# A change to a kernel

A Trainium2 kernel in Tile for eight cores. Each change is traced through the code before it is run; then its result is given, and at the end why.

## The reference

~~~python
import numpy as np
import jax
import jax.numpy as jnp
def _softmax(x, axis=-1):
    return jax.nn.softmax(x, axis=axis)
def _gelu(x):
    return jax.nn.gelu(x, approximate=True)
def _silu(x):
    return jax.nn.silu(x)
def _sigmoid(x):
    return jax.nn.sigmoid(x)
def _layernorm(x, axis=-1, eps=1e-05):
    m = jnp.mean(x, axis=axis, keepdims=True)
    v = jnp.var(x, axis=axis, keepdims=True)
    return (x - m) / jnp.sqrt(v + eps)
def _scatter_add(tgt, idx, src, axis=0):
    return tgt.at[idx].add(src)
def _segment_sum(src, seg, n):
    return jax.ops.segment_sum(src, seg, n)
kernel_name = 'mk_recurrent_d1_jaxref_r2_e02a45'
def setup_float32(seed: int=0):
    np.random.seed(seed)
    _w = jnp.asarray
    def _L0_attn_setup():
        import jax, jax.numpy as jnp
        import numpy as np
        TTT_LR = 0.01
        LN_EPS = 1e-05
        key = jax.random.key(0)
        ks = jax.random.split(key, 4)
        B, S, D, DS = (4, 1024, 512, 64)
        sc = 1.0 / np.sqrt(D).astype(np.float32)
        return {'x': jax.random.normal(ks[0], (B, S, D), dtype=jnp.float32), 'Wk': jax.random.normal(ks[1], (DS, D), dtype=jnp.float32) * sc, 'bk': jnp.zeros((DS,), jnp.float32), 'Wv': jax.random.normal(ks[2], (D, D), dtype=jnp.float32) * sc, 'bv': jnp.zeros((D,), jnp.float32), 'Wq': jax.random.normal(ks[3], (DS, D), dtype=jnp.float32) * sc, 'bq': jnp.zeros((DS,), jnp.float32), 'gamma': jnp.ones((D,), jnp.float32), 'beta': jnp.zeros((D,), jnp.float32)}
    _L0_attn_in = _L0_attn_setup()
    def _L0_ffn_setup():
        import jax, jax.numpy as jnp
        import numpy as np
        DIM = 512
        def _reference_tuple_inner(x, W_r, W_k, W_v, mu_r, mu_k):
            B, T, C = x.shape
            x_prev = jnp.concatenate([jnp.zeros((B, 1, C), x.dtype), x[:, :-1, :]], axis=1)
            xr = mu_r * x + (1.0 - mu_r) * x_prev
            xk = mu_k * x + (1.0 - mu_k) * x_prev
            r = jax.nn.sigmoid(jnp.einsum('btc,dc->btd', xr, W_r))
            k = jnp.einsum('btc,dc->btd', xk, W_k)
            k_act = jnp.square(jax.nn.relu(k))
            out = r * jnp.einsum('btc,dc->btd', k_act, W_v)
            new_state = x[:, -1, :]
            return (out, new_state)
        key = jax.random.key(0)
        ks = jax.random.split(key, 6)
        B, T, C = (8, 1024, DIM)
        x = jax.random.normal(ks[0], (B, T, C), dtype=jnp.float32)
        s = 1.0 / np.sqrt(C)
        W_r = jax.random.uniform(ks[1], (C, C), jnp.float32, -s, s)
        W_k = jax.random.uniform(ks[2], (C, C), jnp.float32, -s, s)
        W_v = jax.random.uniform(ks[3], (C, C), jnp.float32, -s, s)
        mu_r = jax.random.uniform(ks[4], (C,), jnp.float32)
        mu_k = jax.random.uniform(ks[5], (C,), jnp.float32)
        return {'x': x, 'W_r': W_r, 'W_k': W_k, 'W_v': W_v, 'mu_r': mu_r, 'mu_k': mu_k}
    _L0_ffn_in = _L0_ffn_setup()
    _d = {'L0_attn_x': _L0_attn_in['x'], 'L0_attn_Wk': _L0_attn_in['Wk'], 'L0_attn_bk': _L0_attn_in['bk'], 'L0_attn_Wv': _L0_attn_in['Wv'], 'L0_attn_bv': _L0_attn_in['bv'], 'L0_attn_Wq': _L0_attn_in['Wq'], 'L0_attn_bq': _L0_attn_in['bq'], 'L0_attn_gamma': _L0_attn_in['gamma'], 'L0_attn_beta': _L0_attn_in['beta'], 'L0_ffn_W_r': _L0_ffn_in['W_r'], 'L0_ffn_W_k': _L0_ffn_in['W_k'], 'L0_ffn_W_v': _L0_ffn_in['W_v'], 'L0_ffn_mu_r': _L0_ffn_in['mu_r'], 'L0_ffn_mu_k': _L0_ffn_in['mu_k']}
    _x0 = _d['L0_attn_x']
    _d['L0_attn_x'] = jax.random.normal(jax.random.fold_in(jax.random.key(0), 1), (2, 4096, 512), dtype=_x0.dtype)
    del _x0
    return _d
def reference_float32(L0_attn_x, L0_attn_Wk, L0_attn_bk, L0_attn_Wv, L0_attn_bv, L0_attn_Wq, L0_attn_bq, L0_attn_gamma, L0_attn_beta, L0_ffn_W_r, L0_ffn_W_k, L0_ffn_W_v, L0_ffn_mu_r, L0_ffn_mu_k):
    def _L0_attn_ref(x, Wk, bk, Wv, bv, Wq, bq, gamma, beta):
        import jax, jax.numpy as jnp
        import numpy as np
        TTT_LR = 0.01
        LN_EPS = 1e-05
        B, S, D = x.shape
        DS = Wk.shape[0]
        mu = jnp.mean(x, axis=-1, keepdims=True)
        var = jnp.mean((x - mu) ** 2, axis=-1, keepdims=True)
        h = (x - mu) * jax.lax.rsqrt(var + LN_EPS) * gamma + beta
        keys = jnp.einsum('bsd,ed->bse', h, Wk) + bk
        values = jnp.einsum('bsd,ed->bse', h, Wv) + bv
        queries = jnp.einsum('bsd,ed->bse', h, Wq) + bq
        def step(W, qkv):
            q_t, k_t, v_t = qkv
            y_t = jnp.einsum('bds,bs->bd', W, q_t)
            pred = jnp.einsum('bds,bs->bd', W, k_t)
            err = pred - v_t
            W = W - TTT_LR * err[:, :, None] * k_t[:, None, :]
            return (W, y_t)
        W0 = jnp.zeros((B, D, DS), x.dtype)
        qs = jnp.swapaxes(queries, 0, 1)
        ks_ = jnp.swapaxes(keys, 0, 1)
        vs = jnp.swapaxes(values, 0, 1)
        _, ys = jax.lax.scan(step, W0, (qs, ks_, vs))
        y = jnp.swapaxes(ys, 0, 1)
        return x + y
    def _L0_ffn_ref(x, W_r, W_k, W_v, mu_r, mu_k):
        import jax, jax.numpy as jnp
        import numpy as np
        DIM = 512
        def _reference_tuple_inner(x, W_r, W_k, W_v, mu_r, mu_k):
            B, T, C = x.shape
            x_prev = jnp.concatenate([jnp.zeros((B, 1, C), x.dtype), x[:, :-1, :]], axis=1)
            xr = mu_r * x + (1.0 - mu_r) * x_prev
            xk = mu_k * x + (1.0 - mu_k) * x_prev
            r = jax.nn.sigmoid(jnp.einsum('btc,dc->btd', xr, W_r))
            k = jnp.einsum('btc,dc->btd', xk, W_k)
            k_act = jnp.square(jax.nn.relu(k))
            out = r * jnp.einsum('btc,dc->btd', k_act, W_v)
            new_state = x[:, -1, :]
            return (out, new_state)
        return _reference_tuple_inner(x, W_r, W_k, W_v, mu_r, mu_k)[0]
    x = L0_attn_x
    xn = _layernorm(x, axis=-1)
    s = _L0_attn_ref(xn, L0_attn_Wk, L0_attn_bk, L0_attn_Wv, L0_attn_bv, L0_attn_Wq, L0_attn_bq, L0_attn_gamma, L0_attn_beta)
    g = _silu(_L0_ffn_ref(xn, L0_ffn_W_r, L0_ffn_W_k, L0_ffn_W_v, L0_ffn_mu_r, L0_ffn_mu_k))
    x = x + s * g
    return x
_drawn_inputs = setup_float32
def setup_float32(seed=0):
    import zlib
    import numpy as np
    out = dict(_drawn_inputs(seed))
    spreads = {'L0_attn_bk': (0.0, 0.1),
     'L0_attn_bv': (0.0, 0.8),
     'L0_attn_bq': (0.0, 0.465),
     'L0_attn_gamma': (1.0, 0.2),
     'L0_attn_beta': (0.0, 0.1)}
    factors = {'L0_ffn_mu_r': 2.817}
    for name, (base, spread) in spreads.items():
        noise = np.random.default_rng([zlib.crc32(name.encode()), seed]).standard_normal(out[name].shape)
        drawn = base * np.exp(spread * noise) if base else spread * noise
        out[name] = jnp.asarray(drawn.astype(out[name].dtype))
    for name, factor in factors.items():
        out[name] = (out[name] * factor).astype(out[name].dtype)
    return out
def setup_inputs():
    return {k: jnp.asarray(v).astype(jnp.bfloat16) for k, v in setup_float32(0).items()}
def reference(**inputs):
    out = reference_float32(**{k: v.astype(jnp.float32) for k, v in inputs.items()})
    return jax.tree.map(lambda v: v.astype(jnp.bfloat16), out)
~~~

## The kernel

This version passes the check below. Lines that stand in the diff are not repeated here, as marked.

~~~python
# ... lines 1 to 3 stand in the diff
from concourse.kernels.custom_comms.operand import get_peer_info
GROUPS = [list(range(8))]
ALU = mybir.AluOpType
ACT = mybir.ActivationFunctionType
BF = mybir.dt.bfloat16
F32 = mybir.dt.float32
LR = 0.01
# ... lines 11 to 35 stand in the diff
        for r in range(8):
            t[k, r] = (r // 4 == k // 4) and (r % 4 < k % 4)
        t[k, 8] = k % 4 != 0
    return t
def kernel(tc, ins, outs):
    nc = tc.nc
    x, out = ins["L0_attn_x"], outs[0]
    V, S, P, T = nc.vector, nc.scalar, nc.gpsimd, nc.tensor
    xf = x[:, :, :].flatten_outer_dims()
# ... lines 45 to 133 stand in the diff
            V.bn_aggr(mv[:, i, :], bs[:])
            if i % 2:
# ... lines 136 to 294 stand in the diff
        xnh = wk.tile([1, 512], BF, name="xnh")
        flag = wk.tile([1, 1], BF, name="flag")
# ... lines 297 to 302 stand in the diff
        ph = big()
# ... lines 304 to 324 stand in the diff
                pk = big()
                for cb in range(4):
                    T.matmul(pk[:], wkT[:, cb, 128 * d:128 * d + 128], xk[:, cb, hs], start=cb == 0, stop=cb == 3)
# ... lines 328 to 364 stand in the diff
~~~

## The check

Each version is built for the chip and then run in the instruction-level simulator with its race detector on. The run must end, and the outputs must be finite and agree with the reference within bounds. A version can fail by a data race, a semaphore race, a deadlock, NaN or inf, wrong values, a read of memory that it has not written, or a refusal by the build. The simulator fills memory that was never written with NaN and refuses most reads of bytes that still belong to an earlier tile. Tile gives a tile its slot at its first write; tiles of one tag take their slots in the order in which the code first writes them, while other ready work may be reordered; a deadlock over slots is found when the kernel is built. The race detector takes semaphore waits and drains, with what follows from them, as order. Queue order serves between TensorE's matmuls and transposes, except in the row-tile case below; on another engine it does not order a compute instruction's write after an earlier compute instruction's read, whatever the distance. It also counts as data races, when nothing orders them, two engines on one PSUM bank and 32-partition quadrant, reads included; two matmuls from different row tiles of one tiling mode into one bank and quadrant; and two Pool instructions in which different Q7 cores both read or both write the same 16 partitions, the cores being counted from each operand's start partition. A wait on an engine's compute instruction covers its earlier compute instructions. Most reads of SBUF or PSUM bytes last written under another tensor's name are refused, padding included.

## Change 1, to the kernel above

~~~diff
--- before.py
+++ after.py
@@ -1,3 +1,5 @@
+from contextlib import ExitStack
+import ml_dtypes
 import numpy as np
 from concourse import mybir, bass
 from concourse.libnrt import ArmIdentity, logical_to_physical_core_id
@@ -11,25 +13,31 @@
 EPS = 1e-5
 NT = 8
 def input_shard_spec():
-    return {}
+    c8 = ("core_a", "core_b", "hbm")
+    return {
+        "L0_attn_Wv": (c8, None),
+        "L0_attn_bv": (c8,),
+        "L0_ffn_W_k": (c8, None),
+        "L0_ffn_W_r": (c8, None),
+        "L0_ffn_W_v": (c8, None),
+    }
 def core(arm, r):
     base = arm.logical - arm.logical % 8
     return ArmIdentity(logical_to_physical_core_id(base + r, arm.node_id_4), n=128).pa
 def const_table():
-    t = np.zeros((128, 128 + 256 + 5 * 64 + 128), np.float32)
+    t = np.zeros((128, 832), np.float32)
     i = np.arange(128)[:, None]
     j = np.arange(128)[None, :]
     t[:, 0:128] = i == j
     t[:, 128:256] = i < j
-    t[:, 256:384] = i < j
     r = np.arange(128)[:, None] % 64
     c = np.arange(64)[None, :]
-    for l in range(1, 6):
+    t[:, 256:320] = r == c
+    for l in range(6):
         b = 1 << l
-        t[:, 384 + 64 * (l - 1):384 + 64 * l] = -1.0 * ((r // (2 * b) == c // (2 * b)) & (r // b % 2 == 1) & (c // b % 2 == 0))
-    t[:, 704:768] = -1.0 * ((r // 2 == c // 2) & (r % 2 == 1) & (c % 2 == 0))
-    t[:, 768:832] = -1.0 * ((r // 2 == c // 2) & (r % 2 == 0) & (c % 2 == 1))
-    return t
+        t[:, 320 + 64 * l:384 + 64 * l] = -1.0 * ((r // (2 * b) == c // (2 * b)) & (r // b % 2 == 1) & (c // b % 2 == 0))
+    t[:, 704:768] = -1.0 * ((r // 2 == c // 2) & (r % 2 == 0) & (c % 2 == 1))
+    return t.astype(ml_dtypes.bfloat16)
 def core_table():
     t = np.zeros((8, 16), np.float32)
     for k in range(8):
@@ -45,89 +53,203 @@
     of = out[:, :, :].flatten_outer_dims()
     ctab = nc.inline_tensor(const_table(), name="ctab")
     ktab = nc.inline_tensor(core_table(), name="ktab")
-    from contextlib import ExitStack
+    lo, hi = slice(0, 64), slice(64, 128)
     with ExitStack() as st:
         cp = st.enter_context(tc.sbuf_pool(name="cp", bufs=1))
         wk = st.enter_context(tc.sbuf_pool(name="wk", bufs=2))
         ps = st.enter_context(tc.psum_pool(name="ps", bufs=1))
-        def big(name="pw"):
-            return ps.tile([128, 512], F32, name=name, tag="pw", bufs=3)
-        def dps(name="pd"):
-            return ps.tile([128, 512], F32, name=name, tag="pd", bufs=3)
-        def tps(name="pt"):
-            return ps.tile([128, 1024], BF, name=name, tag="pt", bufs=2)
+        def big():
+            return ps.tile([128, 512], F32, name="pw", tag="pw", bufs=3)
+        def dps():
+            return ps.tile([128, 512], F32, name="pd", tag="pd", bufs=3)
+        def tps():
+            return ps.tile([128, 1024], BF, name="pt", tag="pt", bufs=2)
+        def sb(name, shape, dt=BF):
+            return cp.tile(shape, dt, name=name)
+        wvx = sb("wvx", [128, 8, 384])
+        wx = sb("wx", [128, 8, 768])
+        ev = sb("ev", [128, 8, 576])
+        every = [sb(f"every{i}", [128, 7, 512]) for i in range(NT)]
+        cc = st.enter_context(tc.collective(replica_groups=GROUPS, shared_outs=[wvx[:], wx[:], ev[:]] + [e[:] for e in every], sems=3 + NT))
         pid = nc.sync.partition_id()
-        wkq = cp.tile([128, 512], BF, name="wkq")
-        nc.scalar.dma_start(out=wkq[0:64, :], in_=ins["L0_attn_Wk"][:, :])
-        nc.scalar.dma_start(out=wkq[64:128, :], in_=ins["L0_attn_Wq"][:, :])
-        ct = cp.tile([128, 832], F32, name="ct")
-        nc.scalar.dma_start(out=ct[:], in_=ctab[:, :])
-        par = cp.tile([16, 128], BF, name="par")
-        for k, n in enumerate(["L0_attn_gamma", "L0_attn_beta", "L0_ffn_mu_r", "L0_ffn_mu_k"]):
-            nc.scalar.dma_start(out=par[4 * k:4 * k + 4, :], in_=ins[n][:].rearrange("(a b) -> a b", a=4))
-        brow = cp.tile([1, 640], BF, name="brow")
-        nc.scalar.dma_start(out=brow[:, 0:64], in_=ins["L0_attn_bk"][:].unsqueeze(0))
-        nc.scalar.dma_start(out=brow[:, 64:128], in_=ins["L0_attn_bq"][:].unsqueeze(0))
-        nc.scalar.dma_start(out=brow[:, 128:640], in_=ins["L0_attn_bv"][:].unsqueeze(0))
-        xt = cp.tile([128, NT, 512], BF, name="xt")
+        xt = sb("xt", [128, NT, 512])
         for i in range(0, NT, 2):
             nc.sync.dma_start(out=xt[:, i:i + 2, :], in_=xf[bass.ds(pid * 1024 + i * 128, 256), :].rearrange("(i p) c -> p i c", p=128))
-        km = cp.tile([128, 16], F32, name="km")
+        wkq = sb("wkq", [128, 512])
+        wa = sb("wa", [128, 2, 512])
+        ct = sb("ct", [128, 832])
+        par = sb("par", [16, 128])
+        brow = sb("brow", [1, 192])
+        nc.scalar.dma_start(out=ct[:, 0:128], in_=ctab[:, 0:128])
+        nc.scalar.dma_start(out=wa[lo, 0, :], in_=ins["L0_attn_Wv"][:, :])
+        nc.scalar.dma_start(out=wa[hi, 0, :], in_=ins["L0_ffn_W_k"][:, :])
+        for k, n in enumerate(["L0_attn_gamma", "L0_attn_beta", "L0_ffn_mu_r", "L0_ffn_mu_k"]):
+            P.dma_start(out=par[4 * k:4 * k + 4, :], in_=ins[n][:].rearrange("(a b) -> a b", a=4))
+        P.dma_start(out=brow[:, 0:64], in_=ins["L0_attn_bq"][:].unsqueeze(0))
+        P.dma_start(out=brow[:, 64:128], in_=ins["L0_attn_bk"][:].unsqueeze(0))
+        P.dma_start(out=brow[:, 128:192], in_=ins["L0_attn_bv"][:].unsqueeze(0))
+        nc.scalar.dma_start(out=wkq[lo, :], in_=ins["L0_attn_Wq"][:, :])
+        nc.scalar.dma_start(out=wkq[hi, :], in_=ins["L0_attn_Wk"][:, :])
+        nc.scalar.dma_start(out=wa[lo, 1, :], in_=ins["L0_ffn_W_r"][:, :])
+        nc.scalar.dma_start(out=wa[hi, 1, :], in_=ins["L0_ffn_W_v"][:, :])
+        nc.scalar.dma_start(out=ct[:, 128:832], in_=ctab[:, 128:832])
+        km = sb("km", [128, 16], F32)
         nc.sync.dma_start(out=km[:], in_=ktab[bass.ds(pid, 1), :].partition_broadcast(128))
-        xh = cp.tile([1, 512], BF, name="xh")
+        xh = sb("xh", [1, 512])
         halo_row = nc.s_assert_within(pid * 1024 + 1023 - (pid > 0) * 1024, 0, 8191)
         nc.sync.dma_start(out=xh[:], in_=xf[bass.ds(halo_row, 1), :])
-        wnat = {}
-        for n in ["L0_attn_Wv", "L0_ffn_W_k", "L0_ffn_W_r", "L0_ffn_W_v"]:
-            w = cp.tile([128, 4, 512], BF, name="nat" + n, tag="nat", bufs=2)
-            nc.scalar.dma_start(out=w[:], in_=ins[n][:, :].rearrange("(e p) c -> p e c", p=128))
-            wnat[n] = w
-        eps = cp.tile([128, 1], F32, name="eps")
+        eps = sb("eps", [128, 1], F32)
         V.memset(eps[:], EPS)
-        ident = cp.tile([128, 128], BF, name="ident")
-        V.tensor_copy(ident[:], ct[:, 0:128])
-        mup = ct[:, 128:384]
-        pp = tps("pt")
+        warm = sb("warm", [128, 1], F32)
+        S.activation(warm[:], eps[:], ACT.Sqrt)
+        ident = ct[:, 0:128]
+        ones = sb("ones", [1, 128])
+        V.memset(ones[:], 1.0)
+        xn = sb("xn", [128, NT, 512])
+        mv = sb("mv", [128, NT, 2], F32)
+        rstd = sb("rstd", [128, NT], F32)
+        nmr = sb("nmr", [128, NT], F32)
+        r2 = sb("r2", [128, NT], F32)
+        xnT = sb("xnT", [128, 4, 1 + 1024])
+        kq = sb("kq", [128, NT, 128])
+        kqi = sb("kqi", [128, NT, 320])
+        nr = sb("nr", [128, NT, 320])
+        tt = sb("tt", [128, 2, NT, 64])
+        tf = sb("tf", [128, NT, 128])
+        z = sb("z", [128, NT, 192])
+        qa = sb("qa", [128, NT, 192])
+        ss = sb("ss", [128, NT, 512])
+        ah = sb("ah", [128, NT, 128])
+        pay = sb("pay", [128, 576])
+        vt = sb("vt", [128, NT, 512])
+        P.memset(kqi[lo, :, 0:256], 0.0)
+        pp = tps()
         T.transpose(pp[:, 0:16], par[:], ident[0:16, 0:16])
-        prm = cp.tile([128, 16], F32, name="prm")
+        prm = sb("prm", [128, 16], F32)
         V.tensor_copy(prm[:], pp[:, 0:16])
-        betab = cp.tile([128, 4, 128], BF, name="betab")
+        betab = sb("betab", [128, 4, 128])
         V.tensor_copy(betab[:], prm[:, 4:8].unsqueeze(2).to_broadcast([128, 4, 128]))
-        ones = cp.tile([1, 128], BF, name="ones")
-        V.memset(ones[:], 1.0)
-        wkqT = cp.tile([128, 4, 128], BF, name="wkqT")
-        pk = tps("pt")
-        for cb in range(4):
-            T.transpose(pk[:, 128 * cb:128 * cb + 128], wkq[:, 128 * cb:128 * cb + 128], ident[:])
-        S.copy(wkqT[:], pk[:, 0:512].rearrange("p (a b) -> p a b", a=4))
-        wkqg = cp.tile([128, 4, 128], BF, name="wkqg")
-        for cb in range(4):
-            V.tensor_scalar(wkqg[:, cb, :], wkqT[:, cb, :], prm[:, cb:cb + 1], None, ALU.mult)
-        pb = dps("pd")
+        pv1 = sb("pv1", [128, 384])
+        pv2 = sb("pv2", [128, 3, 4, 64])
+        wvp = sb("wvp", [128, 4, 64])
+        pt = tps()
+        for cb in range(4):
+            T.transpose(pt[:, 128 * cb:128 * cb + 128], wa[:, 0, 128 * cb:128 * cb + 128], ident)
+        pta = pt[:, 0:512].rearrange("p (c w j) -> p c w j", c=4, w=2)
+        S.copy(wvp[:], pta[:, :, 0, :])
+        V.tensor_tensor(pv1[:, 0:256].rearrange("p (c j) -> p c j", c=4), pta[:, :, 0, :], prm[:, 0:4].unsqueeze(2).to_broadcast([128, 4, 64]), ALU.mult)
+        S.copy(pv2[:, 0], pta[:, :, 1, :])
+        pb = dps()
+        for cb in range(4):
+            T.matmul(pb[:, 0:64], betab[:, cb, :], wvp[:, cb, :], start=cb == 0, stop=False)
+        T.matmul(pb[:, 0:64], ones[:], brow[:, 128:192], start=False, stop=True)
+        V.tensor_copy(pv1[:, 256:384].bitcast(F32), pb[:, 0:64])
+        inc1 = cc.remote_dma_broadcast_einops(wvx[:], pv1[:], remote_sem=cc.sems[0], repeat="R p f -> S p R f")
+        cc.wait_inc(cc.sems[0], inc1, acquire=[wvx[:]])
+        wkqT = sb("wkqT", [128, 4, 128])
+        wkqg = sb("wkqg", [128, 4, 128])
+        pk = tps()
+        for cb in range(4):
+            T.transpose(pk[:, 128 * cb:128 * cb + 128], wkq[:, 128 * cb:128 * cb + 128], ident)
+        pka = pk[:, 0:512].rearrange("p (a b) -> p a b", a=4)
+        S.copy(wkqT[:], pka)
+        V.tensor_tensor(wkqg[:], pka, prm[:, 0:4].unsqueeze(2).to_broadcast([128, 4, 128]), ALU.mult)
+        pb = dps()
         for cb in range(4):
             T.matmul(pb[:, 0:128], betab[:, cb, :], wkqT[:, cb, :], start=cb == 0, stop=False)
         T.matmul(pb[:, 0:128], ones[:], brow[:, 0:128], start=False, stop=True)
-        bkq = cp.tile([128, 128], F32, name="bkq")
+        bkq = sb("bkq", [128, 128], F32)
         V.tensor_copy(bkq[:], pb[:, 0:128])
-        xn = cp.tile([128, NT, 512], BF, name="xn")
-        mv = cp.tile([128, NT, 2], F32, name="mv")
-        rstd = cp.tile([128, NT], F32, name="rstd")
-        r2 = cp.tile([128, NT], F32, name="r2")
-        xnT = cp.tile([128, 4, 1 + 1024], BF, name="xnT", tag="xnT", bufs=1)
-        kq = cp.tile([128, NT, 128], BF, name="kq")
-        kqi = cp.tile([64, NT, 320], BF, name="kqi")
-        V.tensor_copy(kqi[:, :, 256:320], ct[0:64, 0:64].unsqueeze(1).to_broadcast([64, NT, 64]))
-        nr = cp.tile([128, NT, 320], BF, name="nr")
-        tt = cp.tile([128, 2, NT, 64], BF, name="tt")
-        def wtrans(n, dst):
-            w = wnat[n]
-            for c2 in range(2):
-                pt = tps("pt")
-                for cc in range(2):
-                    cb = 2 * c2 + cc
-                    for e in range(4):
-                        T.transpose(pt[:, 512 * cc + 128 * e:512 * cc + 128 * e + 128], w[:, e, 128 * cb:128 * cb + 128], ident[:])
-                S.copy(dst[:, 2 * c2:2 * c2 + 2, :], pt[:].rearrange("p (a b) -> p a b", a=2))
+        pt = tps()
+        for cb in range(4):
+            T.transpose(pt[:, 128 * cb:128 * cb + 128], wa[:, 1, 128 * cb:128 * cb + 128], ident)
+        S.copy(pv2[:, 1:3].rearrange("p w c j -> p c w j"), pt[:, 0:512].rearrange("p (c w j) -> p c w j", c=4, w=2))
+        inc2 = cc.remote_dma_broadcast_einops(wx[:], pv2[:].rearrange("p w c j -> p (w c j)"), remote_sem=cc.sems[1], repeat="R p f -> S p R f")
+        cc.wait_inc(cc.sems[1], inc2, acquire=[wx[:]])
+        wx5 = wx[:].rearrange("p r (w c j) -> p w c r j", w=3, c=4)
+        wkT = sb("wkT", [128, 4, 512])
+        for cb in range(4):
+            P.tensor_copy(wkT[:, cb, :].rearrange("p (r j) -> p r j", r=8), wx5[:, 0, cb])
+        wv4 = wvx[:, :, 0:256].rearrange("p r (c j) -> p c r j", c=4)
+        bv = wvx[:, :, 256:384].bitcast(F32)
+        def chunk_front(h):
+            hs = slice(4 * h, 4 * h + 4)
+            pq = dps()
+            for k in range(4 * h, 4 * h + 4):
+                for cb in range(4):
+                    T.matmul(pq[:, 128 * (k % 4):128 * (k % 4) + 128], xnT[:, cb, 1 + 128 * k:129 + 128 * k], wkqg[:, cb, :], start=cb == 0, stop=cb == 3)
+            for k in range(4 * h, 4 * h + 4):
+                V.scalar_tensor_tensor(kq[:, k, :], pq[:, 128 * (k % 4):128 * (k % 4) + 128], r2[:, k:k + 1], bkq[:], ALU.mult, ALU.add)
+            pt = tps()
+            for k in range(4):
+                T.transpose(pt[:, 128 * k:128 * k + 128], kq[:, 4 * h + k, :], ident)
+            ptr = pt[:, 0:512].rearrange("p (a b) -> p a b", a=4)
+            S.copy(kqi[hi, hs, 0:128], ptr[hi])
+            V.tensor_copy(kqi[hi, hs, 128:256], ptr[lo])
+            P.tensor_scalar(nr[:, hs, 256:320], kq[:, hs, 64:128], LR, None, ALU.mult)
+            pc = dps()
+            for k in range(4 * h, 4 * h + 4):
+                for u in range(2):
+                    a = slice(64 * u, 64 * u + 64)
+                    T.matmul(pc[a, 64 * (k % 4):64 * (k % 4) + 64], kqi[hi, k, a], kqi[hi, k, a], start=True, stop=True)
+            for s in range(2):
+                t0 = wk.tile([128, 4, 64], BF, name="t0")
+                m = ct[:, 320:384] if s == 0 else ct[:, 704:768]
+                V.scalar_tensor_tensor(t0[:], pc[:, 0:256].rearrange("p (a b) -> p a b", a=4), LR, m.unsqueeze(1).to_broadcast([128, 4, 64]), ALU.mult, ALU.mult)
+                V.tensor_tensor(tt[:, s, hs], t0[:], ct[:, 256:320].unsqueeze(1).to_broadcast([128, 4, 64]), ALU.add)
+            for k2 in range(4 * h, 4 * h + 4, 2):
+                pg = dps()
+                for k in (k2, k2 + 1):
+                    T.matmul(pg[:, 256 * (k % 2):256 * (k % 2) + 256], kqi[:, k, 0:128], kqi[:, k, 0:256], start=True, stop=True)
+                V.scalar_tensor_tensor(nr[:, k2:k2 + 2, 0:256], pg[:].rearrange("p (a b) -> p a b", a=2), LR,
+                                       mu2[:].unsqueeze(1).to_broadcast([128, 2, 256]), ALU.mult, ALU.mult)
+        def level(h, l):
+            hs = slice(4 * h, 4 * h + 4)
+            ks = range(4 * h, 4 * h + 4)
+            pf = dps()
+            for k in ks:
+                for u in range(2):
+                    a = slice(64 * u, 64 * u + 64)
+                    T.matmul(pf[a, 64 * (k % 4):64 * (k % 4) + 64], nr[a, k, a], tt[a, 0, k, :], start=True, stop=True)
+            fn = wk.tile([128, 4, 64], BF, name="fn")
+            V.tensor_tensor(fn[:], pf[:, 0:256].rearrange("p (a b) -> p a b", a=4),
+                            ct[:, 320 + 64 * l:384 + 64 * l].unsqueeze(1).to_broadcast([128, 4, 64]), ALU.mult)
+            pu = dps()
+            for k in ks:
+                for u in range(2):
+                    a = slice(64 * u, 64 * u + 64)
+                    T.matmul(pu[a, 64 * (k % 4):64 * (k % 4) + 64], tt[a, 1, k, :], fn[a, k % 4, :], start=True, stop=True)
+            for k in ks:
+                for u in range(2):
+                    a = slice(64 * u, 64 * u + 64)
+                    T.matmul(pu[a, 256 + 64 * (k % 4):320 + 64 * (k % 4)], fn[a, k % 4, :], tt[a, 1, k, :], start=True, stop=True)
+            V.tensor_tensor(tt[:, :, hs], pu[:].rearrange("p (s a b) -> p s a b", s=2, a=4), tt[:, :, hs], ALU.add)
+        def merge(h):
+            hs = slice(4 * h, 4 * h + 4)
+            ks = range(4 * h, 4 * h + 4)
+            pf = dps()
+            for k in ks:
+                T.matmul(pf[hi, 64 * (k % 4):64 * (k % 4) + 64], nr[lo, k, hi], tt[lo, 0, k, :], start=True, stop=True)
+            fm = wk.tile([128, 4, 64], BF, name="fm")
+            S.mul(fm[hi], pf[hi, 0:256].rearrange("p (a b) -> p a b", a=4), -1.0)
+            S.copy(tf[lo, hs, lo], tt[lo, 0, hs])
+            S.copy(tf[hi, hs, hi], tt[hi, 0, hs])
+            pu = dps()
+            for k in ks:
+                T.matmul(pu[hi, 64 * (k % 4):64 * (k % 4) + 64], tt[hi, 1, k, :], fm[hi, k % 4, :], start=True, stop=True)
+            V.tensor_copy(tf[hi, hs, lo], pu[hi, 0:256].rearrange("p (a b) -> p a b", a=4))
+            for k2 in range(4 * h, 4 * h + 4, 2):
+                pz = dps()
+                for k in (k2, k2 + 1):
+                    T.matmul(pz[:, 192 * (k % 2):192 * (k % 2) + 192], tf[:, k, :], nr[:, k, 128:320], start=True, stop=True)
+                S.copy(z[:, k2:k2 + 2, :], pz[:, 0:384].rearrange("p (a b) -> p a b", a=2))
+            for k2 in range(4 * h, 4 * h + 4, 2):
+                pz = dps()
+                for k in (k2, k2 + 1):
+                    T.matmul(pz[:, 192 * (k % 2):192 * (k % 2) + 192], kq[:, k, :], z[:, k, :], start=True, stop=True)
+                V.tensor_tensor(qa[hi, k2:k2 + 2, :], kqi[hi, k2:k2 + 2, 128:320], pz[hi, 0:384].rearrange("p (a b) -> p a b", a=2), ALU.subtract)
+        mu2 = sb("mu2", [128, 256])
+        V.tensor_copy(mu2[:].rearrange("p (a b) -> p a b", a=2), ct[:, 128:256].unsqueeze(1).to_broadcast([128, 2, 128]))
         for i in range(NT):
             bs = wk.tile([128, 6], F32, name="bs")
             V.bn_stats(bs[:], xt[:, i, :])
@@ -136,159 +258,85 @@
                 a = slice(i - 1, i + 1)
                 S.activation(rstd[:, a], mv[:, a, 1], ACT.Sqrt, bias=eps[:])
                 V.reciprocal(rstd[:, a], rstd[:, a])
-                v2 = wk.tile([128, 2], F32, name="v2")
+                V.scalar_tensor_tensor(nmr[:, a], mv[:, a, 0], -1.0, rstd[:, a], ALU.mult, ALU.mult)
+                pt = tps()
+                for k in (i - 1, i):
+                    if k % 2:
+                        V.tensor_scalar(xn[:, k, :], xt[:, k, :], mv[:, k, 0:1], rstd[:, k:k + 1], ALU.subtract, ALU.mult)
+                    else:
+                        S.activation(xn[:, k, :], xt[:, k, :], ACT.Identity, bias=nmr[:, k:k + 1], scale=rstd[:, k:k + 1])
+                    for cb in range(4):
+                        o = 256 * cb + 128 * (k % 2)
+                        T.transpose(pt[:, o:o + 128], xn[:, k, 128 * cb:128 * cb + 128], ident)
+                S.copy(xnT[:, :, 1 + 128 * (i - 1):1 + 128 * (i + 1)], pt[:].rearrange("p (a b) -> p a b", a=4))
+            if i % 4 == 3:
+                a = slice(i - 3, i + 1)
+                v2 = wk.tile([128, 4], F32, name="v2")
                 V.tensor_tensor(v2[:], rstd[:, a], rstd[:, a], ALU.mult)
                 V.tensor_tensor(v2[:], v2[:], mv[:, a, 1], ALU.mult)
                 S.activation(r2[:, a], v2[:], ACT.Sqrt, bias=eps[:])
                 V.reciprocal(r2[:, a], r2[:, a])
-                pt = tps("pt")
-                for k in (i - 1, i):
-                    V.tensor_scalar(xn[:, k, :], xt[:, k, :], mv[:, k, 0:1], rstd[:, k:k + 1], ALU.subtract, ALU.mult)
-                    for cb in range(4):
-                        o = 256 * cb + 128 * (k % 2)
-                        T.transpose(pt[:, o:o + 128], xn[:, k, 128 * cb:128 * cb + 128], ident[:])
-                S.copy(xnT[:, :, 1 + 128 * (i - 1):1 + 128 * (i + 1)], pt[:].rearrange("p (a b) -> p a b", a=4))
-            if i % 4 == 3:
-                h = i // 4
-                pq = dps("pd")
-                for k in range(4 * h, 4 * h + 4):
-                    for cb in range(4):
-                        T.matmul(pq[:, 128 * (k % 4):128 * (k % 4) + 128], xnT[:, cb, 1 + 128 * k:129 + 128 * k], wkqg[:, cb, :], start=cb == 0, stop=cb == 3)
-                for k in range(4 * h, 4 * h + 4):
-                    V.scalar_tensor_tensor(kq[:, k, :], pq[:, 128 * (k % 4):128 * (k % 4) + 128], r2[:, k:k + 1], bkq[:], ALU.mult, ALU.add)
-                hs = slice(4 * h, 4 * h + 4)
-                P.tensor_scalar(nr[:, hs, 256:320], kq[:, hs, 0:64], LR, None, ALU.mult)
-                pt = tps("pt")
-                for k in range(4 * h, 4 * h + 4):
-                    for s in range(2):
-                        o = 256 * (k % 4) + 128 * s
-                        T.transpose(pt[0:64, o:o + 128], kq[:, k, 64 * s:64 * s + 64], ident[:])
-                S.copy(kqi[:, hs, 0:256], pt[0:64, :].rearrange("p (a b) -> p a b", a=4))
-                for k2 in range(4 * h, 4 * h + 4, 2):
-                    pg = dps("pd")
-                    for k in (k2, k2 + 1):
-                        T.matmul(pg[:, 256 * (k % 2):256 * (k % 2) + 256], kqi[:, k, 0:128], kqi[:, k, 0:256], start=True, stop=True)
-                    V.scalar_tensor_tensor(nr[:, k2:k2 + 2, 0:256], pg[:].rearrange("p (a b) -> p a b", a=2), LR,
-                                           mup.unsqueeze(1).to_broadcast([128, 2, 256]), ALU.mult, ALU.mult)
-        pc = dps("pd")
-        for k in range(NT):
-            for u in range(2):
-                a = slice(64 * u, 64 * u + 64)
-                T.matmul(pc[a, 64 * k:64 * k + 64], kqi[:, k, a], kqi[:, k, a], start=True, stop=True)
-        for s in range(2):
-            t0 = wk.tile([128, NT, 64], BF, name="t0")
-            V.scalar_tensor_tensor(t0[:], pc[:].rearrange("p (a b) -> p a b", a=NT), LR,
-                                   ct[:, 704 + 64 * s:768 + 64 * s].unsqueeze(1).to_broadcast([128, NT, 64]), ALU.mult, ALU.mult)
-            for u in range(2):
-                a = slice(64 * u, 64 * u + 64)
-                V.tensor_tensor(tt[a, s], t0[a], ct[a, 64 * u:64 * u + 64].unsqueeze(1).to_broadcast([64, NT, 64]), ALU.add)
+                chunk_front(i // 4)
+        V.tensor_copy(kqi[hi, :, 256:320], ct[hi, 256:320].unsqueeze(1).to_broadcast([64, NT, 64]))
+        P.memset(tf[lo, :, hi], 0.0)
+        P.memset(qa[lo], 0.0)
+        P.memset(ss[lo], 0.0)
+        P.memset(ss[hi, 0, :], 0.0)
+        P.memset(ah[:], 0.0)
         for l in range(1, 6):
-            pf = dps("pd")
-            for k in range(NT):
-                for u in range(2):
-                    a = slice(64 * u, 64 * u + 64)
-                    T.matmul(pf[a, 64 * k:64 * k + 64], nr[a, k, a], tt[a, 0, k, :], start=True, stop=True)
-            fn = wk.tile([128, NT, 64], BF, name="fn")
-            V.tensor_tensor(fn[:], pf[:].rearrange("p (a b) -> p a b", a=NT),
-                            ct[:, 384 + 64 * (l - 1):384 + 64 * l].unsqueeze(1).to_broadcast([128, NT, 64]), ALU.mult)
-            pu = [dps("pd"), dps("pd")]
-            for k in range(NT):
-                for u in range(2):
-                    a = slice(64 * u, 64 * u + 64)
-                    T.matmul(pu[0][a, 64 * k:64 * k + 64], tt[a, 1, k, :], fn[a, k, :], start=True, stop=True)
-            for k in range(NT):
-                for u in range(2):
-                    a = slice(64 * u, 64 * u + 64)
-                    T.matmul(pu[1][a, 64 * k:64 * k + 64], fn[a, k, :], tt[a, 1, k, :], start=True, stop=True)
-            for s in range(2):
-                V.tensor_tensor(tt[:, s], pu[s][:].rearrange("p (a b) -> p a b", a=NT), tt[:, s], ALU.add)
-        tf = cp.tile([128, NT, 128], BF, name="tf")
-        P.memset(tf[0:64, :, 64:128], 0.0)
-        lo, hi = slice(0, 64), slice(64, 128)
-        pf = dps("pd")
-        for k in range(NT):
-            T.matmul(pf[hi, 64 * k:64 * k + 64], nr[lo, k, hi], tt[lo, 0, k, :], start=True, stop=True)
-        fm = wk.tile([128, NT, 64], BF, name="fm")
-        S.mul(fm[hi], pf[hi, :].rearrange("p (a b) -> p a b", a=NT), -1.0)
-        P.tensor_copy(tf[lo, :, lo], tt[lo, 0])
-        P.tensor_copy(tf[hi, :, hi], tt[hi, 0])
-        pu = dps("pd")
-        for k in range(NT):
-            T.matmul(pu[hi, 64 * k:64 * k + 64], tt[hi, 1, k, :], fm[hi, k, :], start=True, stop=True)
-        V.tensor_copy(tf[hi, :, lo], pu[hi, :].rearrange("p (a b) -> p a b", a=NT))
-        z = cp.tile([128, NT, 192], BF, name="z")
-        qa = cp.tile([64, NT, 192], BF, name="qa")
-        for k2 in range(0, NT, 2):
-            pz = dps("pd")
-            for k in (k2, k2 + 1):
-                T.matmul(pz[:, 192 * (k % 2):192 * (k % 2) + 192], tf[:, k, :], nr[:, k, 128:320], start=True, stop=True)
-            S.copy(z[:, k2:k2 + 2, :], pz[:, 0:384].rearrange("p (a b) -> p a b", a=2))
-        for k2 in range(0, NT, 2):
-            pz = dps("pd")
-            for k in (k2, k2 + 1):
-                T.matmul(pz[0:64, 192 * (k % 2):192 * (k % 2) + 192], kq[:, k, 0:64], z[:, k, :], start=True, stop=True)
-            V.tensor_tensor(qa[:, k2:k2 + 2, :], kqi[:, k2:k2 + 2, 128:320], pz[0:64, 0:384].rearrange("p (a b) -> p a b", a=2), ALU.subtract)
-        wvT = cp.tile([128, 4, 512], BF, name="wvT", tag="wvT", bufs=1)
-        wtrans("L0_attn_Wv", wvT)
-        wvg = cp.tile([128, 4, 512], BF, name="wvg")
-        for cb in range(4):
-            P.tensor_scalar(wvg[:, cb, :], wvT[:, cb, :], prm[:, cb:cb + 1], None, ALU.mult)
-        pb = big()
-        for cb in range(4):
-            T.matmul(pb[:], betab[:, cb, :], wvT[:, cb, :], start=cb == 0, stop=False)
-        T.matmul(pb[:], ones[:], brow[:, 128:640], start=False, stop=True)
-        bv = cp.tile([128, 512], F32, name="bv")
-        V.tensor_copy(bv[:], pb[:])
-        vt = cp.tile([128, NT, 512], BF, name="vt")
-        for i in range(NT):
+            level(0, l)
+            level(1, l)
+        merge(0)
+        merge(1)
+        def vproj(i):
             pv = big()
             for cb in range(4):
-                T.matmul(pv[:], xnT[:, cb, 1 + 128 * i:129 + 128 * i], wvg[:, cb, :], start=cb == 0, stop=cb == 3)
-            V.scalar_tensor_tensor(vt[:, i, :], pv[:], r2[:, i:i + 1], bv[:], ALU.mult, ALU.add)
-        sh = cp.tile([64, NT, 512], BF, name="sh")
-        ah = cp.tile([64, NT, 64], BF, name="ah")
-        pay = cp.tile([64, 576], BF, name="pay")
-        ev = cp.tile([64, 8, 576], BF, name="ev")
-        every = [cp.tile([128, 7, 512], BF, name=f"every{i}") for i in range(NT)]
-        id64 = ident[0:64, 0:64]
-        cc = st.enter_context(tc.collective(replica_groups=GROUPS, shared_outs=[ev[:]] + [e[:] for e in every], sems=1 + NT))
+                T.matmul(pv[:], xnT[:, cb, 1 + 128 * i:129 + 128 * i], wv4[:, cb], start=cb == 0, stop=cb == 3)
+            V.scalar_tensor_tensor(vt[:, i, :].rearrange("p (r j) -> p r j", r=8), pv[:].rearrange("p (r j) -> p r j", r=8), r2[:, i:i + 1], bv, ALU.mult, ALU.add)
+        for i in range(NT):
+            vproj(i)
+        V.tensor_copy(ah[hi, 0, lo], ct[hi, 256:320])
         for c in range(NT):
-            pc_ = dps("pd")
-            T.matmul(pc_[0:64, :], z[:, c, 128:192], vt[:, c, :], start=True, stop=c == 0)
+            pc_ = dps()
+            T.matmul(pc_[:], z[:, c, 64:192], vt[:, c, :], start=True, stop=c == 0)
             if c:
-                T.matmul(pc_[0:64, :], qa[:, c, 128:192], sh[:, c, :], start=False, stop=True)
-            S.copy(sh[:, c + 1, :] if c < 7 else pay[:, 64:576], pc_[0:64, :])
-            pa = dps("pd")
+                T.matmul(pc_[:], qa[:, c, 64:192], ss[:, c, :], start=False, stop=True)
+            S.copy(ss[hi, c + 1, :] if c < 7 else pay[hi, 64:576], pc_[hi, :])
+            pa = dps()
             if c < 7:
-                T.matmul(pa[0:64, 0:64], qa[:, c, 128:192], ah[:, c, :] if c else id64, start=True, stop=True)
-                V.tensor_copy(ah[:, c + 1, :], pa[0:64, 0:64])
+                T.matmul(pa[:, 0:64], qa[:, c, 64:192], ah[:, c, lo], start=True, stop=True)
+                V.tensor_copy(ah[hi, c + 1, lo], pa[hi, 0:64])
             else:
-                T.matmul(pa[0:64, 0:64], ah[:, c, :], qa[:, c, 128:192], start=True, stop=True)
-                V.tensor_tensor(pay[:, 0:64], pa[0:64, 0:64], ct[0:64, 0:64], ALU.subtract)
-        inc = cc.remote_dma_broadcast_einops(ev[:], pay[:], remote_sem=cc.sems[0], repeat="R p f -> S p R f")
-        cc.wait_inc(cc.sems[0], inc, acquire=[ev[:]])
-        qat = cp.tile([64, NT, 128], BF, name="qat")
+                T.matmul(pa[hi, 0:64], ah[hi, c, lo], qa[hi, c, 128:192], start=True, stop=True)
+                V.tensor_tensor(pay[hi, 0:64], pa[hi, 0:64], ct[hi, 256:320], ALU.subtract)
+        inc = cc.remote_dma_broadcast_einops(ev[hi], pay[hi], remote_sem=cc.sems[2], repeat="R p f -> S p R f")
+        cc.wait_inc(cc.sems[2], inc, acquire=[ev[hi]])
+        mi = sb("mi", [128, 8, 64])
+        V.tensor_tensor(mi[hi], ct[hi, 256:320].unsqueeze(1).to_broadcast([64, 8, 64]), km[hi, 0:8].unsqueeze(2).to_broadcast([64, 8, 64]), ALU.mult)
         for k4 in range(2):
-            pz = dps("pd")
+            pz = dps()
             for k in range(4 * k4, 4 * k4 + 4):
-                T.matmul(pz[0:64, 128 * (k % 4):128 * (k % 4) + 128], ah[:, k, :] if k else id64, qa[:, k, 0:128], start=True, stop=True)
-            S.copy(qat[:, 4 * k4:4 * k4 + 4, :], pz[0:64, :].rearrange("p (a b) -> p a b", a=4))
-        mi = cp.tile([64, 8, 64], BF, name="mi")
-        for r in range(8):
-            P.tensor_scalar(mi[:, r, :], id64, km[0:64, r:r + 1], None, ALU.mult)
-        ea = cp.tile([64, 8, 64], BF, name="ea")
-        V.tensor_tensor(ea[:], ev[:, :, 0:64], km[0:64, 0:8].unsqueeze(2).to_broadcast([64, 8, 64]), ALU.mult)
-        es = cp.tile([64, 4, 64], BF, name="es")
-        V.tensor_tensor(es[:], ea[:, 0:4], ea[:, 4:8], ALU.add)
-        sin = [cp.tile([64, 512], BF, name=f"sin{i}") for i in range(3)]
+                T.matmul(pz[:, 128 * (k % 4):128 * (k % 4) + 128], ah[:, k, :], qa[:, k, 0:128], start=True, stop=True)
+            S.copy(qa[lo, 4 * k4:4 * k4 + 4, 0:128], pz[lo, :].rearrange("p (a b) -> p a b", a=4))
+        ea = sb("ea", [128, 8, 64])
+        V.tensor_tensor(ea[hi], ev[hi, :, 0:64], km[hi, 0:8].unsqueeze(2).to_broadcast([64, 8, 64]), ALU.mult)
+        es = sb("es", [128, 4, 64])
+        V.tensor_tensor(es[hi], ea[hi, 0:4], ea[hi, 4:8], ALU.add)
+        sin = [sb(f"sin{i}", [128, 512]) for i in range(2)]
         for i in range(3):
-            pi = dps("pd")
-            T.matmul(pi[0:64, :], mi[:, i, :], ev[:, i, 64:576], start=True, stop=False)
-            T.matmul(pi[0:64, :], mi[:, 4 + i, :], ev[:, 4 + i, 64:576], start=False, stop=i == 0)
+            pi = dps()
+            o = pi[hi, :] if i < 2 else pi[lo, :]
+            T.matmul(o, mi[hi, i, :], ev[hi, i, 64:576], start=True, stop=False)
+            T.matmul(o, mi[hi, 4 + i, :], ev[hi, 4 + i, 64:576], start=False, stop=i == 0)
             if i:
-                T.matmul(pi[0:64, :], id64, sin[i - 1][:], start=False, stop=False)
-                T.matmul(pi[0:64, :], es[:, i, :], sin[i - 1][:], start=False, stop=True)
-            V.tensor_copy(sin[i][:], pi[0:64, :])
+                T.matmul(o, ct[hi, 256:320], sin[i - 1][hi], start=False, stop=False)
+                T.matmul(o, es[hi, i, :], sin[i - 1][hi], start=False, stop=True)
+            if i < 2:
+                V.tensor_copy(sin[i][hi], o)
+            else:
+                V.tensor_copy(ss[lo, 0, :], o)
+                for c in range(1, NT):
+                    V.tensor_copy(ss[lo, c, :], ss[lo, 0, :])
         bsh = wk.tile([1, 6], F32, name="bsh")
         mvh = wk.tile([1, 2], F32, name="mvh")
         rh = wk.tile([1, 1], F32, name="rh")
@@ -297,6 +345,7 @@
         V.bn_stats(bsh[:], xh[:])
         V.bn_aggr(mvh[:], bsh[:])
         S.activation(rh[:], mvh[:, 1:2], ACT.Sqrt, bias=eps[0:1])
+        S.activation(warm[0:1, :], rh[:], ACT.Silu)
         V.reciprocal(rh[:], rh[:])
         V.tensor_scalar(xnh[:], xh[:], mvh[:, 0:1], rh[:], ALU.subtract, ALU.mult)
         V.tensor_copy(flag[:], km[0:1, 8:9])
@@ -304,21 +353,16 @@
         for cb in range(4):
             T.matmul(ph[:, cb:cb + 1], xnh[:, 128 * cb:128 * cb + 128], flag[:], start=True, stop=True)
         V.tensor_copy(xnT[:, :, 0:1], ph[:, 0:4].unsqueeze(2))
-        wkT = cp.tile([128, 4, 512], BF, name="wkT")
-        wtrans("L0_ffn_W_k", wkT)
-        wrT = cp.tile([128, 4, 512], BF, name="wrT")
-        wtrans("L0_ffn_W_r", wrT)
-        wfT = cp.tile([128, 4, 512], BF, name="wfT", tag="wvT", bufs=1)
-        wtrans("L0_ffn_W_v", wfT)
-        dT = cp.tile([128, 4, 1024], BF, name="dT")
-        xk = cp.tile([128, 4, 1024], BF, name="xk")
+        dT = sb("dT", [128, 4, 1024])
+        xk = sb("xk", [128, 4, 1024])
         xr = dT
         for cb in range(4):
-            V.tensor_tensor(dT[:, cb, :], xnT[:, cb, 1:1025], xnT[:, cb, 0:1024], ALU.subtract)
+            P.tensor_tensor(dT[:, cb, :], xnT[:, cb, 1:1025], xnT[:, cb, 0:1024], ALU.subtract)
             V.scalar_tensor_tensor(xk[:, cb, :], dT[:, cb, :], prm[:, 12 + cb:13 + cb], xnT[:, cb, 0:1024], ALU.mult, ALU.add)
         for cb in range(4):
-            V.scalar_tensor_tensor(xr[:, cb, :], dT[:, cb, :], prm[:, 8 + cb:9 + cb], xnT[:, cb, 0:1024], ALU.mult, ALU.add)
-        ka = cp.tile([128, 4, 1024], BF, name="ka", tag="xnT", bufs=1)
+            S.activation(dT[:, cb, :], dT[:, cb, :], ACT.Copy, scale=prm[:, 8 + cb:9 + cb])
+            P.tensor_tensor(xr[:, cb, :], dT[:, cb, :], xnT[:, cb, 0:1024], ALU.add)
+        ka = sb("ka", [128, 4, 1024])
         for h in range(2):
             hs = slice(512 * h, 512 * h + 512)
             for d in range(4):
@@ -328,37 +372,34 @@
                 rl = wk.tile([128, 512], BF, name="rl")
                 S.activation(rl[:], pk[:], ACT.Relu)
                 V.tensor_tensor(ka[:, d, hs], rl[:], rl[:], ALU.mult)
-        fin = [xt[:, i, :] for i in range(NT)]
         for i in range(NT):
             a = slice(128 * i, 128 * i + 128)
             pr = big()
             for cb in range(4):
-                T.matmul(pr[:], xr[:, cb, a], wrT[:, cb, :], start=cb == 0, stop=cb == 3)
-            th = wk.tile([128, 512], BF, name="th")
+                T.matmul(pr[:], xr[:, cb, a], wx5[:, 1, cb], start=cb == 0, stop=cb == 3)
+            th = wk.tile([128, 512], BF, name="th", bufs=4)
             S.activation(th[:], pr[:], ACT.Tanh, scale=0.5)
             pv = big()
             for cb in range(4):
-                T.matmul(pv[:], ka[:, cb, a], wfT[:, cb, :], start=cb == 0, stop=cb == 3)
-            pr2 = wk.tile([128, 512], BF, name="pr2")
-            V.scalar_tensor_tensor(pr2[:], th[:], 1.0, pv[:], ALU.add, ALU.mult)
+                T.matmul(pv[:], ka[:, cb, a], wx5[:, 2, cb], start=cb == 0, stop=cb == 3)
+            V.scalar_tensor_tensor(th[:], th[:], 1.0, pv[:], ALU.add, ALU.mult)
             g = wk.tile([128, 512], BF, name="g")
-            S.activation(g[:], pr2[:], ACT.Silu, scale=0.5)
+            S.activation(g[:], th[:], ACT.Silu, scale=0.5)
             py = big()
-            T.matmul(py[:], ident[:], xn[:, i, :], start=True, stop=False)
+            T.matmul(py[:], ident, xn[:, i, :], start=True, stop=False)
             T.matmul(py[:], z[:, i, 0:128], vt[:, i, :], start=False, stop=False)
-            if i:
-                T.matmul(py[:], qa[:, i, 0:128], sh[:, i, :], start=False, stop=False)
-            T.matmul(py[:], qat[:, i, :], sin[2][:], start=False, stop=True)
+            T.matmul(py[:], qa[:, i, 0:128], ss[:, i, :], start=False, stop=True)
             V.tensor_tensor(g[:], py[:], g[:], ALU.mult)
-            P.tensor_tensor(fin[i], g[:], xt[:, i, :], ALU.add)
+            P.tensor_tensor(xt[:, i, :], g[:], xt[:, i, :], ALU.add)
             for arm in tc.SwitchCoreId([mybir.EngineType.Pool], n=128):
                 r = arm.logical % 8
                 if r == 0:
                     n = sum(get_peer_info(core(arm, s), arm.pa).peer_dma_mask.bit_count() for s in range(1, 8))
-                    cc.wait_inc(cc.sems[1 + i], n, acquire=[every[i][:]])
+                    cc.wait_inc(cc.sems[3 + i], n, acquire=[every[i][:]])
                 else:
                     info = get_peer_info(arm.pa, core(arm, 0))
-                    cc.remote_dma(every[i][:, r - 1], fin[i], remote_sem=cc.sems[1 + i], pid=info.peer_pid, routing_id=info.peer_routing_id, dma_engine_mask=info.peer_dma_mask)
+                    cc.remote_dma(every[i][:, r - 1], xt[:, i, :], remote_sem=cc.sems[3 + i], pid=info.peer_pid, routing_id=info.peer_routing_id, dma_engine_mask=info.peer_dma_mask)
+            ov = of.rearrange("(r i p) c -> i p r c", r=8, i=NT)[i]
             with tc.If(pid == 0):
-                nc.sync.dma_start(out=of.rearrange("(r i p) c -> i p r c", r=8, i=NT)[i][:, 0, :], in_=fin[i])
-                nc.sync.dma_start(out=of.rearrange("(r i p) c -> i p r c", r=8, i=NT)[i][:, 1:8, :], in_=every[i][:])
+                nc.sync.dma_start(out=ov[:, 0, :], in_=xt[:, i, :])
+                nc.sync.dma_start(out=ov[:, 1:8, :], in_=every[i][:])
~~~

### Trace

1. Hunks in order.
   - Imports: `ExitStack` moves to the top and `ml_dtypes` is added.
   - `input_shard_spec` now splits Wv, bv, W_k, W_r and W_v eight ways. `const_table` is bf16, with its columns rearranged.
   - Pools: `pw` 3, `pd` 3 and `pt` 2 PSUM banks stay. Early tiles `wvx`, `wx`, `ev` and `every` are shared outputs, with `sems=3 + NT`.
   - Loads: q now precedes k in `wkq` and `brow`.
   - Weights: each core transposes its own 64 rows and broadcasts `pv1` and `pv2` on sems 0 and 1.
   - The chunk solve is split into `chunk_front`, `level` and `merge`, with key state on partitions 64-127.
   - Scan: `ss` and `qa` hold two halves of one 128-row contraction. The state broadcast moves to sem 2.
   - FFN: some work moves to Pool and ScalarE, `ka` gets its own slot, `th` gets bufs 4.
   - Tail: sems become `3 + i`, and `fin` becomes `xt`.

2. Does the table match its readers? Columns are identity 0:128, `i < j` 128:256, mod-64 identity 256:320, masks `320 + 64 * l` for l=0..5 ending at 704, and the upper mask 704:768. `level` with l=1 reads 384:448 and with l=5 reads 640:704. The s=0 seed reads 320:384, which equals the old 704:768. All values are 0 or ±1, exact in bf16. `mu2` doubles the strict mask as the old table did. Consistent.

3. Does the q/k swap hold everywhere? `kq[:, k, 0:64]` is q and 64:128 is k. After the transpose `ptr[hi]` is kᵀ and goes to columns 0:128; `ptr[lo]` is qᵀ and goes to 128:256. `nr[:, hs, 256:320]` scales `kq[:, hs, 64:128]`, which is k. `pz[hi]` of `kq[:, k, :]` against z is kᵀz, subtracted from `kqi[hi, .., 128:320]`, that is [qᵀ, I]. `brow` puts bq first too. The algebra is kept.

4. Which bytes of the half-filled tiles are read?
   - `pg` reads `kqi[:, k, 0:256]` on all rows; the low rows come from `P.memset(kqi[lo, :, 0:256], 0.0)`. Low 256:320 is read by nobody.
   - High 256:320 is written before `merge` reads it.
   - `tf[lo, :, hi]` is memset and the other three blocks are written in `merge`.
   - `qa[lo]`, `ss[lo]`, `ss[hi, 0]` and all of `ah` are memset before the scan. `pay`, `ev`, `mi`, `ea`, `es` and `fm` are read only at `hi`; `sin` likewise.
   No unwritten byte is read.

5. Scan by hand.
   - c=0: `pc_` is z alone, and rows 64-127 hold z[128:192]ᵀ·v, copied to `ss[hi, 1]`.
   - c=3: the added product has zero low halves of `qa` and `ss`, leaving `qa[hi, 3]` against `ss[hi, 3]`, the old term.
   - c=7: the result goes to `pay[hi, 64:576]`, and `pa[hi]` minus the identity to `pay[hi, 0:64]`.
   - Afterwards `ah[:, k, :]` against `qa[:, k, 0:128]` gives Aᵀq on rows 0-63, put in `qa[lo]`. `ss[lo, c]` receives the incoming state for all c.
   - `py` then takes one 128-row product equal to the former two; for i=0, `ss[hi, 0]` is zero.
   The overwrite of zeros follows the scan's reads in program order, and Tile inserts those waits.

6. Row tiles and PSUM. In `level`, u=0 uses rows 0-63 into partitions 0-63 and u=1 rows 64-127 into 64-127, so the quadrants are disjoint. In `chunk_front`, `pc` has both halves contracting over `kqi[hi]`, one row tile. The `pi` groups all contract over `hi`. No second `start=True` lands inside an open accumulation group: `pq` finishes each k's four matmuls before the next. Banks sum to 3+3+2=8. Each `pd` tile is evacuated before the third later one needs its slot, with no tile held across `level` calls, so no slot cycle appears.

7. Can weights come out in a wrong layout? `pt` columns are (c, w, j). `pv1` holds c·64+j scaled by gamma, then 64 fp32 biases in 256:384. `wv4[:, cb]` is [128, 8, 64], reading output column 64r+j. `wx5` splits 768 as w·256+c·64+j, matching `pv2`. The order of shards against R rests on the spec's axis order; the code gives the same r for `pid * 1024` and for `ev`. Whether `T.matmul` takes a [128, 8, 64] moving operand with a [128, 512] output is a builder matter; both have 512 columns in one bank.

8. Does the fp32 bias carried as bf16 bring NaN? Low halves can look like bf16 NaN, but only the broadcast moves them in that view; VectorE reads them through `.bitcast(F32)`. The payload is finite there.

9. Semaphores and waits. Sems 0, 1 and 2 each get one broadcast and one `wait_inc`; 3..10 serve the tail, eleven in all, equal to `3 + NT`. Every core sends each broadcast before it waits for it, and in the tail cores 1-7 send and only core 0 waits, so no cycle arises. Removing `wtrans` removes only Tile-made waits.

10. Engine rules.
   - Pool touches only SBUF: `wkT`, `dT`, `xr`, `nr`, `xt` and others. Pool's hi-based `P.memset(ss[hi, 0, :])` shares no bytes with another Pool write.
   - `dT` goes Pool, VectorE read, ScalarE in place, Pool in place: cross-engine dependences that Tile waits on.
   - VectorE's paired SBUF inputs start in one quadrant (`ct[hi]` with `km[hi]`, `ev[hi]` with `km[hi]`).
   - `ACT.Copy` with a [128,1] scale is the affine form; the Trainium skill's ScalarE page states that scale may be a per-partition pointer.

11. SBUF bytes per partition, padded to 32.
   - Shared: 6144+12288+9216+57344=84992.
   - `xt` 8192, loads and small ones 6784: 99968.
   - `xn` and statistics 8352, `xnT` 8224: 116544.
   - `kq`, `kqi`, `nr`, `tt`, `tf`, `z`, `qa` 22528: 139072.
   - `ss`, `ah`, `pay`, `vt` 19584: 158656.
   - `prm` to `mu2` 11072: 169728.
   - `mi`, `ea`, `es`, `sin` 4608: 174336.
   - `dT`, `xk`, `ka` 24576: 198912.
   - `wk`: t0, fn, fm 3072, small 384, xnh 2048, rl 2048, th 4096, g 2048, giving 212608.
   The Trainium skill's SBUF page gives 224 less 16 KiB, about 208 KiB, usable. It fits by about 200 bytes, with nothing visible to add; the old kernel sums to about 211008.

12. Forecast. No certain fault was met. The riskiest new access is the 128-row `qa`/`ss` product, closed by the `P.memset(qa[lo], 0.0)` and `P.memset(ss[lo], 0.0)` lines. Residual risk is a build refusal: the margin of about 200 bytes first, then the three-dimensional moving operand. A pass is the likelier outcome.

Verdict before the run: it passes the check (chance of passing: 74 in 100).

### Result

The version produced NaN or inf.

~~~text
concourse.bass_interp.WorkerFailure: Worker process crashed during simulation: 8 (exit code 1)
Worker 8 raised bass_rust.NonfiniteError: pv1_201 has 128 nan elements, 0.26041666666666663%
~~~

## Trying a fix

`pv1` holds 128 × 384 = 49152 bf16 elements. The message's 128 NaN elements are 0.26041666 percent of that, which fits one bad column across 128 partitions. `betab` and `ones` give every partition the same 64 sums, and `V.tensor_copy(pv1[:, 256:384].bitcast(F32), pb[:, 0:64])` stores them as fp32. Read as bf16, a low half with exponent bits all ones is NaN. The broadcast reads `pv1[:]` in that type, so step 8 saw the pattern and wrongly let it pass. The repair sends bf16 numbers: 64 rounded biases in 256:320, read without a cast. A separate fp32 `bv` would need 2048 bytes. `pay` and `pv2` hold real bf16. Separately, `P.memset(ss[hi, 0, :], 0.0)` puts cores 0-3 on partitions 64-127, where `P.memset(ah[:], 0.0)` uses cores 4-7. The check's wording counts that where nothing orders the two, so VectorE takes it.

~~~diff
--- before.py
+++ after.py
@@ -67,5 +67,5 @@
         def sb(name, shape, dt=BF):
             return cp.tile(shape, dt, name=name)
-        wvx = sb("wvx", [128, 8, 384])
+        wvx = sb("wvx", [128, 8, 320])
         wx = sb("wx", [128, 8, 768])
         ev = sb("ev", [128, 8, 576])
@@ -130,5 +130,5 @@
         betab = sb("betab", [128, 4, 128])
         V.tensor_copy(betab[:], prm[:, 4:8].unsqueeze(2).to_broadcast([128, 4, 128]))
-        pv1 = sb("pv1", [128, 384])
+        pv1 = sb("pv1", [128, 320])
         pv2 = sb("pv2", [128, 3, 4, 64])
         wvp = sb("wvp", [128, 4, 64])
@@ -144,5 +144,5 @@
             T.matmul(pb[:, 0:64], betab[:, cb, :], wvp[:, cb, :], start=cb == 0, stop=False)
         T.matmul(pb[:, 0:64], ones[:], brow[:, 128:192], start=False, stop=True)
-        V.tensor_copy(pv1[:, 256:384].bitcast(F32), pb[:, 0:64])
+        V.tensor_copy(pv1[:, 256:320], pb[:, 0:64])
         inc1 = cc.remote_dma_broadcast_einops(wvx[:], pv1[:], remote_sem=cc.sems[0], repeat="R p f -> S p R f")
         cc.wait_inc(cc.sems[0], inc1, acquire=[wvx[:]])
@@ -172,5 +172,5 @@
             P.tensor_copy(wkT[:, cb, :].rearrange("p (r j) -> p r j", r=8), wx5[:, 0, cb])
         wv4 = wvx[:, :, 0:256].rearrange("p r (c j) -> p c r j", c=4)
-        bv = wvx[:, :, 256:384].bitcast(F32)
+        bv = wvx[:, :, 256:320]
         def chunk_front(h):
             hs = slice(4 * h, 4 * h + 4)
@@ -282,5 +282,5 @@
         P.memset(qa[lo], 0.0)
         P.memset(ss[lo], 0.0)
-        P.memset(ss[hi, 0, :], 0.0)
+        V.memset(ss[hi, 0, :], 0.0)
         P.memset(ah[:], 0.0)
         for l in range(1, 6):
~~~

Every element sent is then a finite bf16 value, and sender and receiver agree on 320 columns. `wvx` shrinks by 1024 bytes and `pv1` by 128, so space is no new risk, and the semaphore counts stay. The value bias gains one bf16 rounding, at most about 0.2 to 0.4 percent of itself, before `vt` is rounded to bf16 anyway. The bounds should absorb it. A later fault that the NaN hid is the larger risk. Chance of passing: 77 in 100.

The patched version passed the check.

The run confirms that the build and the check accept bf16 biases; it was not run on a chip. The patch removes the trigger and gives up fp32 precision of the value bias. "Read as bf16, a low half with exponent bits all ones is NaN" needs a nonzero fraction too; a zero fraction is infinity. The `ss` memset's move to VectorE was never run alone, so a need for it is unproven.

## Why change 1 failed

The check fails a version for NaN or inf, and the run shows that this reaches an intermediate bf16 tile whose bytes are only carried. Before the change `bv` was an F32 tile that each core computed for itself and never sent, so its bits had no bf16 reading. The fp32 arithmetic was not at fault.

On a chip only the checker objects: the broadcast would copy the same bits and `.bitcast(F32)` would restore the finite bias (not run).

The trace in hindsight. Step 8 reached the place and closed it with "but only the broadcast moves them in that view". It took moved bytes as untested, though the check lists "NaN or inf" beside its rule on the outputs. `pv1 = sb("pv1", [128, 384])` takes the default `dt=BF`, so the NaN view is the tile's own.

A count would have shown the odds: if low halves are about evenly spread, 254 of 65536 patterns are NaN, and 64 biases on each of 8 cores give 512 halves, so about two bad ones are expected.

Step 12's "No certain fault was met" left this out and ranked a build refusal as the main risk; the run got past the build. Step 10 judged `P.memset(ss[hi, 0, :], 0.0)` by shared bytes, where the check speaks of Q7 cores on the same partitions.

To carry over. When a change packs fp32 bits into a bf16 tile through a bitcast, check whether the low halves can read as NaN or infinity where they are read under the tile's own dtype, because this simulator reports them even where only a copy reads them in that type.
